# Splitting the chunk triangular solve into two staggered problem sets on Vector and GpSimd, with the surrounding FFN, output-projection and W-readout work rescheduled

A Trainium2 kernel in raw Bass, reviewed for correctness before it was run.

## The reference

~~~python
import numpy as np
import jax
import jax.numpy as jnp
def _softmax(x, axis=-1):
    return jax.nn.softmax(x, axis=axis)
def _gelu(x):
    return jax.nn.gelu(x, approximate=True)
def _silu(x):
    return jax.nn.silu(x)
def _sigmoid(x):
    return jax.nn.sigmoid(x)
def _layernorm(x, axis=-1, eps=1e-05):
    m = jnp.mean(x, axis=axis, keepdims=True)
    v = jnp.var(x, axis=axis, keepdims=True)
    return (x - m) / jnp.sqrt(v + eps)
def _scatter_add(tgt, idx, src, axis=0):
    return tgt.at[idx].add(src)
def _segment_sum(src, seg, n):
    return jax.ops.segment_sum(src, seg, n)
kernel_name = 'mk_prb_d1_jaxref_r4_e2b38f'
def setup_inputs(seed: int=0):
    np.random.seed(seed)
    _w = jnp.asarray
    def _L0_attn_setup():
        import jax, jax.numpy as jnp
        import numpy as np
        B, L, D, H = (2, 512, 512, 16)
        DH = D // H
        EPS = 1e-05
        def _delta_rule(q, k, v, beta):
            def step(S, inp):
                qt, kt, vt, bt = inp
                v_pred = jnp.einsum('bhk,bhkv->bhv', kt, S)
                delta = (vt - v_pred) * bt[..., None]
                S = S + kt[..., None] * delta[:, :, None, :]
                ot = jnp.einsum('bhk,bhkv->bhv', qt, S)
                return (S, ot)
            xs = (q.transpose(2, 0, 1, 3), k.transpose(2, 0, 1, 3), v.transpose(2, 0, 1, 3), beta.transpose(2, 0, 1))
            S0 = jnp.zeros(q.shape[:2] + (q.shape[-1], v.shape[-1]), q.dtype)
            _, o = jax.lax.scan(step, S0, xs)
            return o.transpose(1, 2, 0, 3)
        key = jax.random.key(seed)
        ks = jax.random.split(key, 6)
        s = 0.02
        return {'hidden_states': jax.random.normal(ks[0], (B, L, D), jnp.float32), 'Wq': jax.random.normal(ks[1], (D, D), jnp.float32) * s, 'Wk': jax.random.normal(ks[2], (D, D), jnp.float32) * s, 'Wv': jax.random.normal(ks[3], (D, D), jnp.float32) * s, 'Wb': jax.random.normal(ks[4], (D, H), jnp.float32) * s, 'o_norm_weight': jnp.ones((DH,), jnp.float32), 'Wo': jax.random.normal(ks[5], (D, D), jnp.float32) * s}
    _L0_attn_in = _L0_attn_setup()
    def _L0_ffn_setup():
        import jax, jax.numpy as jnp
        import numpy as np
        B, S, H, I = (1, 64, 512, 1536)
        def _quantized_matmul(x, w, scale):
            wq = w.astype(jnp.float8_e4m3fn).astype(x.dtype)
            y = jnp.einsum('bsi,io->bso', x, wq)
            return y * scale
        key = jax.random.key(seed)
        ks = jax.random.split(key, 7)
        return {'x': jax.random.normal(ks[0], (B, S, H), dtype=jnp.float32), 'gate_w': jax.random.normal(ks[1], (H, I), dtype=jnp.float32) * 0.02, 'up_w': jax.random.normal(ks[2], (H, I), dtype=jnp.float32) * 0.02, 'down_w': jax.random.normal(ks[3], (I, H), dtype=jnp.float32) * 0.02, 'gate_scale': jax.random.uniform(ks[4], (I,), dtype=jnp.float32, minval=0.5, maxval=1.5), 'up_scale': jax.random.uniform(ks[5], (I,), dtype=jnp.float32, minval=0.5, maxval=1.5), 'down_scale': jax.random.uniform(ks[6], (H,), dtype=jnp.float32, minval=0.5, maxval=1.5)}
    _L0_ffn_in = _L0_ffn_setup()
    _d = {'L0_attn_hidden_states': _L0_attn_in['hidden_states'], 'L0_attn_Wq': _L0_attn_in['Wq'], 'L0_attn_Wk': _L0_attn_in['Wk'], 'L0_attn_Wv': _L0_attn_in['Wv'], 'L0_attn_Wb': _L0_attn_in['Wb'], 'L0_attn_o_norm_weight': _L0_attn_in['o_norm_weight'], 'L0_attn_Wo': _L0_attn_in['Wo'], 'L0_ffn_gate_w': _L0_ffn_in['gate_w'], 'L0_ffn_up_w': _L0_ffn_in['up_w'], 'L0_ffn_down_w': _L0_ffn_in['down_w'], 'L0_ffn_gate_scale': _L0_ffn_in['gate_scale'], 'L0_ffn_up_scale': _L0_ffn_in['up_scale'], 'L0_ffn_down_scale': _L0_ffn_in['down_scale']}
    _x0 = _d['L0_attn_hidden_states']
    _d['L0_attn_hidden_states'] = jax.random.normal(jax.random.fold_in(jax.random.key(seed), 1), (2, 4096, 512), dtype=_x0.dtype)
    del _x0
    return _d
def reference(L0_attn_hidden_states, L0_attn_Wq, L0_attn_Wk, L0_attn_Wv, L0_attn_Wb, L0_attn_o_norm_weight, L0_attn_Wo, L0_ffn_gate_w, L0_ffn_up_w, L0_ffn_down_w, L0_ffn_gate_scale, L0_ffn_up_scale, L0_ffn_down_scale):
    def _L0_attn_ref(hidden_states, Wq, Wk, Wv, Wb, o_norm_weight, Wo):
        import jax, jax.numpy as jnp
        import numpy as np
        B, L, D, H = (2, 512, 512, 16)
        DH = D // H
        EPS = 1e-05
        def _delta_rule(q, k, v, beta):
            def step(S, inp):
                qt, kt, vt, bt = inp
                v_pred = jnp.einsum('bhk,bhkv->bhv', kt, S)
                delta = (vt - v_pred) * bt[..., None]
                S = S + kt[..., None] * delta[:, :, None, :]
                ot = jnp.einsum('bhk,bhkv->bhv', qt, S)
                return (S, ot)
            xs = (q.transpose(2, 0, 1, 3), k.transpose(2, 0, 1, 3), v.transpose(2, 0, 1, 3), beta.transpose(2, 0, 1))
            S0 = jnp.zeros(q.shape[:2] + (q.shape[-1], v.shape[-1]), q.dtype)
            _, o = jax.lax.scan(step, S0, xs)
            return o.transpose(1, 2, 0, 3)
        b, l, d = hidden_states.shape
        h = Wb.shape[1]
        dh = d // h
        q = hidden_states @ Wq
        k = hidden_states @ Wk
        v = jax.nn.silu(hidden_states @ Wv)
        def heads(x):
            return x.reshape(b, l, h, dh).transpose(0, 2, 1, 3)
        q, k, v = (heads(q), heads(k), heads(v))
        def l2n(x):
            n = jnp.sqrt(jnp.sum(x * x, axis=-1, keepdims=True))
            return x / jnp.maximum(n, 1e-12)
        q, k = (l2n(q), l2n(k))
        q = q * dh ** (-0.5)
        beta = jax.nn.sigmoid(hidden_states @ Wb).transpose(0, 2, 1)
        o = _delta_rule(q, k, v, beta)
        o = o.transpose(0, 2, 1, 3)
        o = o * jax.lax.rsqrt(jnp.mean(o * o, axis=-1, keepdims=True) + EPS)
        o = o * o_norm_weight
        return o.reshape(b, l, d) @ Wo
    def _L0_ffn_ref(x, gate_w, up_w, down_w, gate_scale, up_scale, down_scale):
        import jax, jax.numpy as jnp
        import numpy as np
        B, S, H, I = (1, 64, 512, 1536)
        def _quantized_matmul(x, w, scale):
            wq = w.astype(jnp.float8_e4m3fn).astype(x.dtype)
            y = jnp.einsum('bsi,io->bso', x, wq)
            return y * scale
        gate = jax.nn.silu(_quantized_matmul(x, gate_w, gate_scale))
        up = _quantized_matmul(x, up_w, up_scale)
        fuse = gate * up
        return _quantized_matmul(fuse, down_w, down_scale)
    x = L0_attn_hidden_states
    xn = _layernorm(x, axis=-1)
    x = x + _L0_attn_ref(xn, L0_attn_Wq, L0_attn_Wk, L0_attn_Wv, L0_attn_Wb, L0_attn_o_norm_weight, L0_attn_Wo) + _L0_ffn_ref(xn, L0_ffn_gate_w, L0_ffn_up_w, L0_ffn_down_w, L0_ffn_gate_scale, L0_ffn_up_scale, L0_ffn_down_scale)
    return x
_drawn_inputs = setup_inputs
def setup_inputs(seed=0):
    import zlib
    import numpy as np
    out = dict(_drawn_inputs(seed))
    spreads = {'L0_attn_o_norm_weight': (1.0, 0.2)}
    factors = {}
    for name, (base, spread) in spreads.items():
        noise = np.random.default_rng([zlib.crc32(name.encode()), seed]).standard_normal(out[name].shape)
        drawn = base * np.exp(spread * noise) if base else spread * noise
        out[name] = jnp.asarray(drawn.astype(out[name].dtype))
    for name, factor in factors.items():
        out[name] = (out[name] * factor).astype(out[name].dtype)
    return out
~~~

## The kernel before

This version passed the check below.

Parts that the change does not touch are left out, as marked.

~~~python
import concourse.bass as bass
from concourse import mybir
from contextlib import ExitStack
BATCH, LENGTH, DM = 2, 4096, 512
HEADS, DH = 16, 32
INNER = 1536
P = 128
SPAN_B = 256
SPANS = LENGTH // SPAN_B
TOK = BATCH * SPAN_B
TILES = TOK // P
CHUNK = 32
STEPS = SPAN_B // CHUNK
BC = BATCH * STEPS
QUADS = P // DH
MS = HEADS // QUADS
KT_ = DM // P
IC = INNER // P
LN_EPS = O_EPS = 1e-05
JOB_K, JOB_V, JOB_B, JOB_Q, JOB_WO, JOB_DN = 0, 4, 8, 9, 21, 41
PROJECTIONS = 13
XT_BANKS = [1, 2, 3, 1]
DENSE, XT_FIRST = 49, 4
DONE_XT = 44
TILED = 32
DONE_UW, DONE_CHAIN = 8, 16
V_STEPS, P_STEPS = 98, 61
FUSE_RING = 4
SPLIT = 11
LOW_FIRST = 3
OUT_AT = {7: 0, 9: 1, 11: 2, 14: 3}
FUSE_AT = {3: 3, 18: 4, 22: 5, 26: 6, 30: 7}
NEWTONS = 3
def gate_up_job(half):
    return 13 + half if half < 8 else 17 + half
def done_dense(job):
    return job if job < JOB_DN + 3 else DENSE - 1
def delta_block_kernel(nc: bass.Bass, x: bass.AP, wq: bass.AP, wk: bass.AP, wv: bass.AP, wb: bass.AP,
                       onw: bass.AP, wo: bass.AP, gate_w: bass.AP, up_w: bass.AP, down_w: bass.AP,
                       gate_s: bass.AP, up_s: bass.AP, down_s: bass.AP, out: bass.AP):
    F32, F16, BF16, I32 = mybir.dt.float32, mybir.dt.float16, mybir.dt.bfloat16, mybir.dt.int32
    ALU = mybir.AluOpType
    ACT = mybir.ActivationFunctionType
    AX = mybir.AxisListType.X
    x_v = x.rearrange("b (i h p) d -> b i p h d", h=2, p=P)
    out_v = out.rearrange("b (i h p) d -> b i p h d", h=2, p=P)
    ctx = ExitStack()
    with ctx:
        def sb(name, shape, dt=F32):
            return ctx.enter_context(nc.sbuf_tensor(name, shape, dt))
        def sem(name):
            return ctx.enter_context(nc.semaphore(name))
        w_hi = sb("w_hi", [P, KT_, 3 * DM + P], F16)
        w_lo = sb("w_lo", [P, KT_, 3 * DM + P], F16)
        wo_hi = sb("wo_hi", [P, MS, DM], F16)
        wo_lo = sb("wo_lo", [P, MS, DM], F16)
        wgu = sb("wgu", [P, KT_, 2 * INNER], F16)
        wd = sb("wd", [P, IC, DM], BF16)
        xs = sb("xs", [P, 2, TILES, DM])
        xt_hi = sb("xt_hi", [P, KT_, TOK], F16)
        xt_lo = sb("xt_lo", [P, KT_, TOK], F16)
        f_hi = sb("f_hi", [P, IC, TOK], F16)
        f_lo = sb("f_lo", [P, IC, TOK], F16)
        sg = sb("sg", [P, 2, TOK])
        fuse = sb("fuse", [P, FUSE_RING, TOK])
        kpv = sb("kpv", [P, 3, MS * BC * DH])
        qt = sb("qt", [P, MS * BC, DH])
        kq = sb("kq", [P, MS * BC, 2, CHUNK])
        at = sb("at", [P, 2048])
        mt = sb("mt", [P, 2048])
        outer_v = sb("outer_v", [P, 512])
        outer_p = sb("outer_p", [P, 256])
        state = sb("state", [P, BATCH, MS, DH])
        bt = sb("bt", [P, BC, CHUNK])
        tb = sb("tb", [P, MS, BC])
        beta = sb("beta", [P, MS * BC])
# ... lines 77 to 83 left out
        ident = sb("ident", [P, P])
        causal = sb("causal", [P, CHUNK])
        ones = sb("ones", [P, 1])
        neg_half = sb("neg_half", [P, MS * BC])
# ... lines 88 to 104 left out
        D = [ctx.enter_context(nc.psum_tensor(f"D{b}", [P, 512], F32)) for b in range(4)]
        T = [ctx.enter_context(nc.psum_tensor(f"T{b}", [P, 512], F32)) for b in range(4)]
# ... lines 107 to 154 left out
        def _(sp):
# ... lines 156 to 163 left out
            for h in range(QUADS):
                sp.dma_start(onw4[32 * h:32 * h + 32, :], onw.rearrange("(d o) -> d o", o=1), allow_slow_non_contiguous=True).then_inc(small_loaded, 16)
            sp.dma_start(gs[:, :], gate_s.rearrange("(c p) -> p c", p=P), allow_slow_non_contiguous=True).then_inc(small_loaded, 16)
            sp.dma_start(us[:, :], up_s.rearrange("(c p) -> p c", p=P), allow_slow_non_contiguous=True).then_inc(small_loaded, 16)
            sp.dma_start(ds_row[:, :], down_s.partition_broadcast(P)).then_inc(small_loaded, 16)
            for n in range(12):
# ... lines 170 to 206 left out
        def _(pe):
            def quads(out, lhs, rhs, start=True, stop=True):
                for h in range(QUADS):
                    s = slice(32 * h, 32 * h + 32)
# ... lines 211 to 237 left out
            def two_spans(it):
                for par in range(2):
                    def since(per_span, n=0):
                        return at_span(it, par, per_span, n)
                    def take(job):
                        before = job - 4
                        if before < 0:
                            pe.wait_ge(*((dn_ready, since(TILES)) if job == 0 else (xt_lo_ready, since(TILES, TILES))))
                        elif before < JOB_V:
                            pe.wait_ge(k_raw, since(MS, before + 1))
# ... lines 248 to 255 left out
                        else:
                            half = before - (PROJECTIONS if before < JOB_WO else PROJECTIONS + TILES)
                            pe.wait_ge(f_ready if half % 2 else sg_ready, since(IC, half // 2 + 1))
                        return job % 4
                    pe.wait_ge(xt_lo_ready, since(TILES, TILES))
# ... lines 261 to 280 left out
                    def gram(g):
                        pe.wait_ge(kq_ready, since(MS, g // 2 + 1))
                        if g < 4:
                            pe.wait_ge(qs_ready if g < 2 else o_ready, since(STEPS))
                        else:
                            pe.wait_ge(p_ready, since(8, g - 3))
                        pe.nop(nofuse=True)
                        for n in range(8):
                            both = kq_flat.rearrange("p (n t) -> p n t", t=2 * CHUNK)[:, 8 * g + n, :]
                            last = quads(T[g % 4][:, 64 * n:64 * n + 64], both[:, 0:CHUNK], both)
                        last.then_inc(tiled_done, 1)
                    for g in range(8):
                        gram(g)
# ... lines 294 to 300 left out
                    for g in range(8):
                        pe.wait_ge(tt_ready, since(2, g // 4 + 1))
                        pe.wait_ge(*((u_ready, since(8, g - 3)) if g >= 4 else (p_ready, since(8, g + 5))))
                        pe.nop(nofuse=True)
                        for n in range(8):
                            pc = 8 * g + n
                            last = quads(T[g % 4][:, 64 * n:64 * n + 64], tt[:, pc, :], kpv[:, 0:3:2, pc * DH:(pc + 1) * DH])
                        last.then_inc(tiled_done, 1)
                        gate_up(16 + g)
                    def down(j, part):
# ... lines 311 to 319 left out
                    for c in range(STEPS):
                        if c == 0:
                            pe.wait_ge(w_ready, since(8, 8))
                        pe.wait_ge(s_ready, since(STEPS, c))
                        pe.wait_ge(*((qs_ready, since(STEPS, c - 1)) if c >= 2 else (u_ready, since(8, 8))))
                        pe.nop(nofuse=True)
                        for b in range(BATCH):
                            for m in range(MS):
                                n, pc = b * MS + m, m * BC + b * STEPS + c
                                last = quads(T[c % 2][:, 64 * n:64 * n + 64], state[:, b, m, :],
                                             kq_flat[:, 64 * pc:64 * pc + 64])
                        last.then_inc(tiled_done, 1)
                        if c % 2 == 0:
                            take(JOB_DN + c // 2)
# ... lines 334 to 338 left out
                        for b in range(BATCH):
                            for m in range(MS):
                                n, pc = b * MS + m, m * BC + b * STEPS + c
                                last = quads(T[2 + c % 2][:, 64 * n:64 * n + 64], vt[:, pc, :],
                                             kpv[:, 0:2, pc * DH:(pc + 1) * DH])
                        last.then_inc(tiled_done, 1)
                        down(c // 2, 2 * (c % 2) + 1)
                        if c == STEPS - 2:
                            for j in range(TILES):
                                pe.wait_ge(xn_ready, since(TILES, TILES + j + 1))
                                pe.wait_ge(*((dn_ready, since(TILES, j + 1)) if j < 3 else (xt_lo_ready, since(TILES, TILES + 1))))
                                transpose_xn(j, XT_BANKS[j])
            two_spans(0)
# ... lines 352 to 359 left out
        def _(act):
# ... lines 361 to 388 left out
            def two_spans(it):
                for par in range(2):
# ... lines 391 to 417 left out
                    def copy_u(g):
                        act.wait_ge(w_ready, since(8, g + 1))
                        nc.scalar.activation(vt[:, 8 * g:8 * g + 8, :],
                                             T[g % 4][:, :].rearrange("p (n a d) -> p n a d", n=8, a=2)[:, :, 1, :],
# ... lines 422 to 444 left out
        def _(pool):
            nc.gpsimd.memset(ident[:, :], 0.0).then_inc(consts, 1)
            pool.wait_ge(consts, 1)
            nc.gpsimd.affine_select(out=ident[:, :], in_=ident[:, :], compare_op=ALU.not_equal, fill=1.0, base=0,
                                    pattern=[[-1, P]], channel_multiplier=1).then_inc(consts, 1)
# ... lines 450 to 452 left out
            nc.gpsimd.memset(sq_acc, 0.0)
            nc.gpsimd.memset(causal[:, :], 1.0).then_inc(consts, 1)
            pool.wait_ge(consts, 3)
            for h in range(QUADS):
                c = causal[32 * h:32 * h + 32, :]
                nc.gpsimd.affine_select(out=c, in_=c, compare_op=ALU.is_ge, fill=0.0, base=0,
                                        pattern=[[1, CHUNK]], channel_multiplier=-1).then_inc(consts, 1)
                pool.wait_ge(consts, 4 + h)
            pool.wait_ge(var_ready, 1)
            nc.gpsimd.tensor_tensor(rstd[:, :], var_e[:, :], neg_half[:, 0:TILES], ALU.pow).then_inc(rstd_ready, 1)
            pool.wait_ge(amax_ready, 5)
            nc.gpsimd.partition_all_reduce(amax_all[:, :], amax[:, :], P, bass.bass_isa.ReduceOp.absmax).then_inc(amax_summed, 1)
            for n in range(8):
                acc = sq_acc[:, (n % 2) * INNER:(n % 2 + 1) * INNER]
                pool.wait_ge(sq_ready, n + 1)
                if n:
                    pool.wait_ge(sq_added, n)
                nc.gpsimd.tensor_tensor(acc, acc, vt_flat[:, 0:INNER], ALU.add).then_inc(sq_added, 1)
            pool.wait_ge(bound2_ready, 1)
            nc.gpsimd.tensor_tensor(b_b[:, :], b_a[:, :], pos_half[:, :], ALU.pow).then_inc(bound_ready, 1)
            pool.wait_ge(ffn_ready, 1)
            def inverse_root(x, y, step, after_last):
                for n in range(NEWTONS):
                    if n:
                        after_last()
                    step(nc.gpsimd.tensor_tensor(newton[:, :], y, y, ALU.mult))
                    after_last()
                    step(nc.gpsimd.tensor_tensor(newton[:, :], newton[:, :], x, ALU.mult))
                    after_last()
                    step(nc.gpsimd.tensor_scalar(newton[:, :], newton[:, :], -0.5, 1.5, ALU.mult, ALU.add))
                    after_last()
                    last = nc.gpsimd.tensor_tensor(y, y, newton[:, :], ALU.mult)
                    if n < NEWTONS - 1:
                        step(last)
                return last
            def o_norm(it, par, step, after_last):
                pool.wait_ge(sso_ready, at_span(it, par, 1, 1))
                inverse_root(sso[:, :], ro[:, :], step, after_last).then_inc(ro_ready, 1)
            def o_low(it, par):
                pool.wait_ge(ohi_ready, at_span(it, par, 1, 1))
                nc.gpsimd.tensor_tensor(o_lo, o_t, o_hi, ALU.subtract).then_inc(olo_ready, 1)
            def two_spans(it):
                for par in range(2):
                    def since(per_span, n=0):
                        return at_span(it, par, per_span, n)
                    steps = [0]
                    def step(ins):
                        ins.then_inc(p_step, 1)
                        steps[0] += 1
                    def after_last():
                        pool.wait_ge(p_step, since(P_STEPS, steps[0]))
                        pool.nop(nofuse=True)
                    o_norm(it, par, step, after_last)
                    pool.wait_ge(ssk_ready, since(1, 1))
                    inverse_root(ssk[:, :], rk[:, :], step, after_last).then_inc(rk_ready, 1)
                    o_low(it, par)
                    def low_part(ic):
                        pool.wait_ge(fhi_ready, since(IC, ic + 1))
                        pool.nop(nofuse=True)
                        nc.gpsimd.tensor_tensor(f_lo[:, ic, :], fuse[:, ic % FUSE_RING, :], f_hi[:, ic, :],
                                                ALU.subtract).then_inc(flo_ready, 1)
                    pool.wait_ge(q_sq, since(MS, MS))
                    pool.wait_ge(kq_ready, since(MS, MS))
                    pool.nop(nofuse=True)
                    nc.gpsimd.memset(t_flat, 0.0).then_inc(zero_ready, 1)
                    for ic in range(LOW_FIRST):
                        low_part(ic)
                    pool.wait_ge(diag_ready, since(1, 1))
                    pool.wait_ge(m_ready, since(2, 2))
                    pool.nop(nofuse=True)
                    for j in range(SPLIT, CHUNK - 1):
                        rows, cols = CHUNK - 1 - j, j + 1 - SPLIT
                        shape = [P, 2, rows, cols]
                        tmp = outer_p[:, 0:2 * rows * cols].rearrange("p (g i c) -> p g i c", g=2, c=cols)
                        if j > SPLIT:
                            after_last()
                        step(nc.gpsimd.tensor_tensor(tmp, m_prob[:, :, j, j + 1:].unsqueeze(3).to_broadcast(shape),
                                                     t_prob[:, :, j, SPLIT:j + 1].unsqueeze(2).to_broadcast(shape), ALU.mult))
                        after_last()
                        rest = t_prob[:, :, j + 1:, SPLIT:j + 1]
                        ins = nc.gpsimd.tensor_tensor(rest, rest, tmp, ALU.subtract)
                        if j < CHUNK - 2:
                            step(ins)
                        else:
                            ins.then_inc(t_ready, 1)
                    for ic in range(LOW_FIRST, IC):
                        low_part(ic)
                    assert steps[0] == P_STEPS, steps
                    def add_down(j):
                        pool.wait_ge(dn_ready, since(TILES, j + 1))
                        pool.nop(nofuse=True)
                        nc.gpsimd.tensor_tensor(xs[:, par, j, :], xs[:, par, j, :], fuse[:, j % 2, :], ALU.add).then_inc(acc_ready, 1)
                    pool.wait_ge(var_ready, since(1, 2))
                    nc.gpsimd.tensor_tensor(rstd[:, :], var_e[:, :], neg_half[:, 0:TILES], ALU.pow).then_inc(rstd_ready, 1)
                    for j in range(TILES):
                        add_down(j)
            two_spans(0)
            with pool.Fori(1, SPANS // 2) as it:
                two_spans(it)
            count = [0]
            def last_step(ins):
                ins.then_inc(p_step, 1)
                count[0] += 1
            def after_last():
                pool.wait_ge(p_step, P_STEPS * SPANS + count[0])
            o_norm(SPANS // 2, 0, last_step, after_last)
            o_low(SPANS // 2, 0)
        @block.vector
        def _(dve):
            def layer_norm_stats(j, par):
                return nc.vector.bn_stats(stats[:, j, :], xs[:, par, j, :])
            def layer_norm_apply(j, par):
                return nc.vector.tensor_scalar(xn[:, j, :], xs[:, par, j, :], mv[:, j, 0:1], rstd[:, j:j + 1],
                                               ALU.subtract, ALU.mult)
            def low_xt(j, bank):
                nc.vector.tensor_tensor(xt_lo[:, :, j * P:(j + 1) * P], D[bank][:, :].rearrange("p (k n) -> p k n", k=KT_),
                                        xt_hi[:, :, j * P:(j + 1) * P], ALU.subtract).then_inc(xt_lo_ready, 1)
            done = [0]
            def one(ins):
                ins.then_inc(set_v, 1)
                done[0] += 1
                dve.wait_ge(set_v, done[0])
            dve.wait_ge(x_loaded, 32)
            for j in range(TILES):
# ... lines 577 to 583 left out
            for j in range(TILES):
                dve.wait_ge(xt_hi_ready, j + 1)
                low_xt(j, XT_BANKS[j])
            flat = lambda t: t[:, :, :].rearrange("p n d -> p (n d)")
            one(nc.vector.memset(w_hi[:, :, 3 * DM:], 0.0))
            one(nc.vector.memset(w_lo[:, :, 3 * DM:], 0.0))
# ... lines 590 to 592 left out
            for n, src in enumerate((flat(qt), flat(kt), flat(vt), wb_raw[:, :, :].rearrange("p k c -> p (k c)"), flat(pt))):
                dve.wait_ge(w_loaded[n], 16)
                nc.vector.tensor_reduce(amax[:, n:n + 1], src, AX, ALU.max, apply_absolute_value=True).then_inc(amax_ready, 1)
            dve.wait_ge(amax_summed, 1)
            one(nc.vector.tensor_scalar(amax_all[:, :], amax_all[:, :], 2.0 ** -100, None, ALU.max))
            one(nc.vector.tensor_scalar(amax_e[:, :].bitcast(I32), amax_all[:, :].bitcast(I32), 0x7F800000, None, ALU.bitwise_and))
            one(nc.vector.tensor_scalar(w_scale[:, :].bitcast(I32), amax_e[:, :].bitcast(I32), -1.0, float((254 + 13) << 23),
                                        ALU.mult, ALU.add))
            one(nc.vector.tensor_scalar(w_inv[:, :].bitcast(I32), amax_e[:, :].bitcast(I32), float(13 << 23), None, ALU.subtract))
            one(nc.vector.tensor_scalar(q_scale[:, :], w_inv[:, 0:1], float(DH) ** -0.5, None, ALU.mult))
            nc.vector.tensor_scalar(w_inv[:, 3:4], w_inv[:, 3:4], 0.5, None, ALU.mult).then_inc(scales_ready, 1)
# ... lines 604 to 607 left out
            for k in range(KT_):
                ins = nc.vector.scalar_tensor_tensor(wb_out(w_lo)[:, k], wb_in[:, k], w_scale[:, 3:4], wb_out(w_hi)[:, k],
                                                     ALU.mult, ALU.subtract)
            ins.then_inc(proj_ready, 1)
            for n, src in enumerate((qt, kt, vt)):
                dve.wait_ge(hi_ready, n + 1)
                nc.vector.scalar_tensor_tensor(w_lo[:, :, n * DM:(n + 1) * DM],
                                               flat(src).rearrange("p (k c) -> p k c", k=KT_), w_scale[:, n:n + 1],
                                               w_hi[:, :, n * DM:(n + 1) * DM], ALU.mult, ALU.subtract).then_inc(proj_ready, 1)
            dve.wait_ge(hi_ready, 4)
            nc.vector.scalar_tensor_tensor(wo_lo[:, :, :], flat(pt).rearrange("p (k c) -> p k c", k=KT_), w_scale[:, 4:5],
                                           wo_hi[:, :, :], ALU.mult, ALU.subtract).then_inc(proj_ready, 1)
            dve.wait_ge(proj_ready, 5)
            def round_piece(n):
# ... lines 622 to 627 left out
            for n in range(8):
                w, c = round_piece(n)
                nc.vector.tensor_tensor(wgu[:, n // 2, (n % 2) * INNER:(n % 2 + 1) * INNER], w, c, ALU.subtract).then_inc(wgu_ready, 1)
                dve.wait_ge(wgu_ready, n + 1)
            dve.wait_ge(norms_full, 1)
# ... lines 633 to 643 left out
            for n in range(8, 12):
                w, c = round_piece(n)
                one(nc.vector.tensor_tensor(w, w, c, ALU.subtract))
                for i in range(3):
                    ic = 3 * (n - 8) + i
                    ins = nc.vector.tensor_scalar(wd[:, ic, :], w[:, i * DM:(i + 1) * DM], row_inv[:, ic:ic + 1], None, ALU.mult)
                ins.then_inc(wd_ready, 1)
                dve.wait_ge(wd_ready, n - 7)
            one(nc.vector.memset(state[:, :, :, :], 0.0))
# ... lines 653 to 661 left out
            def root_guess(x, y):
                return nc.vector.tensor_scalar(y.bitcast(I32), x.bitcast(I32), -0.5, float(0x5F3759DF), ALU.mult, ALU.add)
            def o_sums(it, par, after, step):
                dve.wait_ge(o_sq, at_span(it, par, 1, 1))
                after(step(nc.vector.tensor_reduce(sso[:, :], pt[:, :, :], AX, ALU.add)))
# ... lines 667 to 672 left out
            def two_spans(it):
                for par in range(2):
                    def since(per_span, n=0):
                        return at_span(it, par, per_span, n)
                    steps = [0]
                    def step(ins):
                        ins.then_inc(v_step, 1)
                        steps[0] += 1
                        return steps[0]
                    def after(n):
                        dve.wait_ge(v_step, since(V_STEPS, n))
                    def full(job):
                        dve.wait_ge(dense_done, since(DENSE, XT_FIRST + done_dense(job) + 1))
# ... lines 686 to 691 left out
                    def to_width(m, side):
                        src = (kt, qt)[side]
                        ins = nc.vector.transpose(kq[:, m * BC:(m + 1) * BC, side, :], group(src, m).rearrange("p (n d) -> p n d", d=DH))
                        if side:
                            ins.then_inc(kq_ready, 1)
                    def q_sum(m):
                        dve.wait_ge(q_sq, since(MS, m + 1))
# ... lines 699 to 701 left out
                    to_tokens(JOB_K + 1, group(kt, 1), k_raw)
                    o_sums(it, par, after, step)
                    to_tokens(JOB_K + 2, group(kt, 2), k_raw)
                    to_tokens(JOB_K + 3, group(kt, 3), k_raw)
                    n = o_scale(it, par, step)
                    dve.wait_ge(k_sq, since(1, 1))
                    k_sum = step(nc.vector.tensor_reduce(ssk[:, :], at[:, :].rearrange("p (n d) -> p n d", d=DH), AX, ALU.add))
                    after(k_sum)
                    k_sum = step(nc.vector.tensor_scalar(ssk[:, :], ssk[:, :], 1e-24, None, ALU.max))
                    after(k_sum)
                    root_guess(ssk[:, :], rk[:, :]).then_inc(ssk_ready, 1)
                    to_tokens(JOB_V + 0, group(vt, 0), v_raw)
                    nc.vector.transpose(kq_flat[:, 0:2048], o_tok).then_inc(ot_ready, 1)
                    for m in range(1, MS):
                        to_tokens(JOB_V + m, group(vt, m), v_raw)
                    dve.wait_ge(rk_ready, since(1, 1))
                    n = step(nc.vector.scalar_tensor_tensor(kt[:, :, :], kt[:, :, :], w_inv[:, 1:2], per_token(rk), ALU.mult, ALU.mult))
                    to_tokens(JOB_B, bt[:, :, :].rearrange("p c q -> p (c q)"), b_raw)
                    after(n)
                    dve.wait_ge(olo_ready, since(1, 1))
                    for m in range(MS):
                        to_width(m, 0)
                    dve.wait_ge(tb_ready, since(1, 1))
                    step(nc.vector.tensor_scalar(beta[:, :], tb[:, :, :].rearrange("p m c -> p (m c)"), 0.5, 0.5, ALU.mult, ALU.add))
                    for m in range(MS):
                        to_tokens(JOB_Q + m, group(qt, m), q_raw)
                        dve.wait_ge(q_raw, since(MS, m + 1))
                        to_width(m, 1)
                        if m:
                            q_sum(m - 1)
                    q_sum(MS - 1)
                    after(steps[0])
                    step(nc.vector.tensor_scalar(ssq[:, :], ssq[:, :], 1e-24, O_EPS, ALU.max, ALU.mult))
                    def fuse_tile(ic):
                        bank = full(gate_up_job(2 * ic + 1))
                        dve.wait_ge(sg_ready, since(IC, ic + 1))
                        dve.wait_ge(flo_ready, since(IC, max(0, ic + 1 - FUSE_RING)))
                        nc.vector.scalar_tensor_tensor(fuse[:, ic % FUSE_RING, :], D[bank][:, :], usf[:, ic:ic + 1], sg[:, ic % 2, :],
                                                       ALU.mult, ALU.mult).then_inc(f_ready, 1)
                    def read_gram(g):
                        dve.wait_ge(tiled_done, since(TILED, g + 1))
                        both = T[g % 4][:, :].rearrange("p (n a t) -> p n a t", n=8, a=2)
                        n0 = 8 * (g % 4)
                        step(nc.vector.tensor_tensor(a_nat[:, g // 4, n0:n0 + 8, :], both[:, :, 0, :],
                                                     beta[:, 8 * g:8 * g + 8].unsqueeze(2).to_broadcast([P, 8, CHUNK]), ALU.mult))
                        nc.vector.tensor_tensor(pt[:, 8 * g:8 * g + 8, :], both[:, :, 1, :],
                                                causal[:, :].unsqueeze(1).to_broadcast([P, 8, CHUNK]), ALU.mult).then_inc(p_ready, 1)
                    def by_problem(s):
                        after(steps[0])
                        nc.vector.transpose(m_prob[:, s], a_nat[:, s].rearrange("p n j -> p j n")).then_inc(m_ready, 1)
                    def solve_step(j):
                        rows, cols = CHUNK - 1 - j, min(j + 1, SPLIT)
                        shape = [P, 2, rows, cols]
                        tmp = outer_v[:, 0:2 * rows * cols].rearrange("p (g i c) -> p g i c", g=2, c=cols)
                        after(steps[0])
                        n = step(nc.vector.tensor_tensor(tmp, m_prob[:, :, j, j + 1:].unsqueeze(3).to_broadcast(shape),
                                                         t_prob[:, :, j, 0:cols].unsqueeze(2).to_broadcast(shape), ALU.mult))
                        after(n)
                        rest = t_prob[:, :, j + 1:, 0:cols]
                        step(nc.vector.tensor_tensor(rest, rest, tmp, ALU.subtract))
                    def t_transposed(s):
                        nc.vector.transpose(tt[:, 32 * s:32 * s + 32, :].rearrange("p n t -> p t n"), t_prob[:, s]).then_inc(tt_ready, 1)
                    def add_out(j):
                        bank = full(JOB_WO + j)
                        y = xs[:, 1 - par, j, :]
                        nc.vector.scalar_tensor_tensor(y, D[bank][:, :], w_inv[:, 4:5], y, ALU.mult, ALU.add).then_inc(wo_added, 1)
                    for g in range(8):
                        read_gram(g)
                        if g == 3:
                            dve.wait_ge(zero_ready, since(1, 1))
                            for s in range(2):
                                ins = nc.vector.transpose(t_flat[:, 1024 * s:1024 * (s + 1):CHUNK + 1], beta[:, 32 * s:32 * s + 32])
                            ins.then_inc(diag_ready, 1)
                        if g == 4:
                            by_problem(0)
                        if g in (2, 4, 6):
                            fuse_tile(g // 2 - 1)
                    by_problem(1)
                    dve.wait_ge(m_ready, since(2, 2))
                    dve.wait_ge(acc_ready, since(TILES, 0))
                    dve.wait_ge(diag_ready, since(1, 1))
                    for j in range(CHUNK - 1):
                        solve_step(j)
                        if j in OUT_AT:
                            add_out(OUT_AT[j])
                        if j in FUSE_AT:
                            fuse_tile(FUSE_AT[j])
                    after(steps[0])
                    dve.wait_ge(t_ready, since(1, 1))
                    t_transposed(0)
                    t_transposed(1)
                    for g in range(8):
                        dve.wait_ge(tiled_done, since(TILED, DONE_UW + g + 1))
                        nc.vector.transpose(kq[:, 8 * g:8 * g + 8, 0, :],
                                            T[g % 4][:, :].rearrange("p (n a d) -> p n a d", n=8, a=2)[:, :, 0, :]).then_inc(w_ready, 1)
                        if g in (2, 4, 6):
                            fuse_tile(7 + g // 2)
                    fuse_tile(IC - 1)
                    def read_down(j):
                        bank = full(JOB_DN + j)
                        if j == 0:
                            dve.wait_ge(flo_ready, since(IC, IC))
                        dve.wait_ge(acc_ready, since(TILES, max(0, j - 1)))
                        nc.vector.tensor_tensor(fuse[:, j % 2, :], D[bank][:, :], ds_row[:, :], ALU.mult).then_inc(dn_ready, 1)
                    for c in range(STEPS):
                        halves = lambda bank: bank[:, :].rearrange("p (b m a t) -> p b m a t", b=BATCH, m=MS, a=2)
                        blocks = lambda tmp: tmp[:, 0:256].rearrange("p (b m t) -> p b m t", b=BATCH, m=MS)
                        dve.wait_ge(tiled_done, since(TILED, DONE_CHAIN + 2 * c + 1))
                        nc.vector.transpose(blocks(outer_v), halves(T[c % 2])[:, :, :, 0, :]).then_inc(ws_read, 1)
                        if c == 0:
                            dve.wait_ge(u_ready, since(8, 8))
                        dve.wait_ge(ws_read, since(STEPS, c + 1))
                        u = u_v[:, :, c]
                        nc.vector.tensor_tensor(u, u, blocks(outer_v), ALU.subtract).then_inc(r_ready, 1)
                        if c == 0:
                            dve.wait_ge(x_loaded, since(32, 64))
                            dve.nop(nofuse=True)
                            step(layer_norm_stats(0, 1 - par))
                            step(layer_norm_stats(1, 1 - par))
                        elif c == 1:
                            step(layer_norm_stats(2, 1 - par))
                            step(layer_norm_stats(3, 1 - par))
                        elif c == 2:
                            after(steps[0])
                            dve.nop(nofuse=True)
                            for j in range(TILES):
                                step(nc.vector.bn_aggr(mv[:, j, :], stats[:, j, :]))
                            after(steps[0])
                            nc.vector.tensor_scalar(var_e[:, :], mv[:, :, 1], LN_EPS, None, ALU.add).then_inc(var_ready, 1)
                        elif c in (3, 4):
                            dve.wait_ge(rstd_ready, since(1, 2))
                            for j in (2 * c - 6, 2 * c - 5):
                                layer_norm_apply(j, 1 - par).then_inc(xn_ready, 1)
                        dve.wait_ge(tiled_done, since(TILED, DONE_CHAIN + 2 * c + 2))
                        n = step(nc.vector.transpose(blocks(outer_p), halves(T[2 + c % 2])[:, :, :, 0, :]))
                        after(n)
                        nc.vector.tensor_tensor(state[:, :, :, :], state[:, :, :, :], blocks(outer_p), ALU.add).then_inc(s_ready, 1)
                        dve.wait_ge(qs_ready, since(STEPS, c + 1))
                        nc.vector.tensor_tensor(ot_v[:, :, c], ot_v[:, :, c], halves(T[2 + c % 2])[:, :, :, 1, :],
# ... lines 841 to 847 left out
                    read_down(3)
                    assert steps[0] == V_STEPS, steps
            two_spans(0)
            with dve.Fori(1, SPANS // 2) as it:
                two_spans(it)
            o_by_token(SPANS // 2, 0)
            count = [0]
            def last_step(ins):
                ins.then_inc(v_step, 1)
                count[0] += 1
                return count[0]
            def last_after(n):
                dve.wait_ge(v_step, V_STEPS * SPANS + n)
            o_sums(SPANS // 2, 0, last_after, last_step)
            last_after(o_scale(SPANS // 2, 0, last_step))
            nc.vector.transpose(kq_flat[:, 0:2048], o_tok).then_inc(ot_ready, 1)
            dve.wait_ge(acc_ready, TILES * SPANS)
            for j in range(TILES):
                dve.wait_ge(dense_done, XT_FIRST + SPANS * DENSE + j + 1)
                y = xs[:, 1, j, :]
                nc.vector.scalar_tensor_tensor(y, D[j][:, :], w_inv[:, 4:5], y, ALU.mult, ALU.add).then_inc(wo_added, 1)
_INS = ['L0_attn_hidden_states', 'L0_attn_Wq', 'L0_attn_Wk', 'L0_attn_Wv', 'L0_attn_Wb', 'L0_attn_o_norm_weight',
        'L0_attn_Wo', 'L0_ffn_gate_w', 'L0_ffn_up_w', 'L0_ffn_down_w', 'L0_ffn_gate_scale', 'L0_ffn_up_scale',
        'L0_ffn_down_scale']
def kernel(**inputs):
# ... lines 873 to 878 left out
    for name in _INS:
        a = _np.ascontiguousarray(inputs[name])
        arrays[f"in_{name}_dram"] = a
        args.append(nc.dram_tensor(f"in_{name}_dram", a.shape, _mybir.dt.from_np(a.dtype), kind="ExternalInput").ap())
    out = nc.dram_tensor("out_0_dram", (BATCH, LENGTH, DM), _mybir.dt.float32, kind="ExternalOutput").ap()
# ... lines 884 to 887 left out
~~~

## The change

The triangular solve that builds T ran on both problem sets at once, after all eight gram groups had been read. The new version starts set 0 as soon as its four gram groups are in, and runs set 1 `LEAD = 8` steps behind. One set's products and subtractions then fill the other's dependency waits. T for set 0 is transposed early, so the tensor engine can begin the U/W products, and Vector the first W readouts, while set 1 is still being solved. The FFN fuse tiles, low parts and output additions are placed at new points of the longer loop.

~~~diff
--- before.py
+++ after.py
@@ -23,14 +23,17 @@
 DENSE, XT_FIRST = 49, 4
 DONE_XT = 44
 TILED = 32
 DONE_UW, DONE_CHAIN = 8, 16
-V_STEPS, P_STEPS = 98, 61
+V_STEPS, P_STEPS = 160, 100
 FUSE_RING = 4
 SPLIT = 11
-LOW_FIRST = 3
-OUT_AT = {7: 0, 9: 1, 11: 2, 14: 3}
-FUSE_AT = {3: 3, 18: 4, 22: 5, 26: 6, 30: 7}
+LOW_FIRST = 4
+LOW_AT = {18: 1, 30: 2}
+LEAD = 8
+OUT_AT = {10: 0, 12: 1, 14: 2, 17: 3}
+FUSE_AT = {8: 3, 20: 4, 24: 5, 28: 6, 32: 7}
+W_AT = {34: 0, 36: 1, 38: 2}
 NEWTONS = 3
 def gate_up_job(half):
     return 13 + half if half < 8 else 17 + half
 def done_dense(job):
@@ -514,28 +517,33 @@
                     pool.wait_ge(q_sq, since(MS, MS))
                     pool.wait_ge(kq_ready, since(MS, MS))
                     pool.nop(nofuse=True)
                     nc.gpsimd.memset(t_flat, 0.0).then_inc(zero_ready, 1)
-                    for ic in range(LOW_FIRST):
-                        low_part(ic)
+                    low_part(0)
                     pool.wait_ge(diag_ready, since(1, 1))
-                    pool.wait_ge(m_ready, since(2, 2))
-                    pool.nop(nofuse=True)
-                    for j in range(SPLIT, CHUNK - 1):
-                        rows, cols = CHUNK - 1 - j, j + 1 - SPLIT
-                        shape = [P, 2, rows, cols]
-                        tmp = outer_p[:, 0:2 * rows * cols].rearrange("p (g i c) -> p g i c", g=2, c=cols)
-                        if j > SPLIT:
+                    for s in range(2):
+                        pool.wait_ge(m_ready, since(2, s + 1))
+                        pool.nop(nofuse=True)
+                        for j in range(SPLIT, CHUNK - 1):
+                            rows, cols = CHUNK - 1 - j, j + 1 - SPLIT
+                            shape = [P, rows, cols]
+                            tmp = outer_p[:, 0:rows * cols].rearrange("p (i c) -> p i c", c=cols)
+                            if j > SPLIT:
+                                after_last()
+                            step(nc.gpsimd.tensor_tensor(tmp, m_prob[:, s, j, j + 1:].unsqueeze(2).to_broadcast(shape),
+                                                         t_prob[:, s, j, SPLIT:j + 1].unsqueeze(1).to_broadcast(shape), ALU.mult))
                             after_last()
-                        step(nc.gpsimd.tensor_tensor(tmp, m_prob[:, :, j, j + 1:].unsqueeze(3).to_broadcast(shape),
-                                                     t_prob[:, :, j, SPLIT:j + 1].unsqueeze(2).to_broadcast(shape), ALU.mult))
-                        after_last()
-                        rest = t_prob[:, :, j + 1:, SPLIT:j + 1]
-                        ins = nc.gpsimd.tensor_tensor(rest, rest, tmp, ALU.subtract)
-                        if j < CHUNK - 2:
-                            step(ins)
-                        else:
-                            ins.then_inc(t_ready, 1)
+                            rest = t_prob[:, s, j + 1:, SPLIT:j + 1]
+                            ins = nc.gpsimd.tensor_tensor(rest, rest, tmp, ALU.subtract)
+                            if j < CHUNK - 2:
+                                step(ins)
+                            else:
+                                ins.then_inc(t_ready, 1)
+                            if s == 0 and j in LOW_AT:
+                                low_part(LOW_AT[j])
+                        if s == 0:
+                            for ic in range(1 + len(LOW_AT), LOW_FIRST):
+                                low_part(ic)
                     for ic in range(LOW_FIRST, IC):
                         low_part(ic)
                     assert steps[0] == P_STEPS, steps
                     def add_down(j):
@@ -748,53 +756,72 @@
                                                 causal[:, :].unsqueeze(1).to_broadcast([P, 8, CHUNK]), ALU.mult).then_inc(p_ready, 1)
                     def by_problem(s):
                         after(steps[0])
                         nc.vector.transpose(m_prob[:, s], a_nat[:, s].rearrange("p n j -> p j n")).then_inc(m_ready, 1)
-                    def solve_step(j):
-                        rows, cols = CHUNK - 1 - j, min(j + 1, SPLIT)
-                        shape = [P, 2, rows, cols]
-                        tmp = outer_v[:, 0:2 * rows * cols].rearrange("p (g i c) -> p g i c", g=2, c=cols)
-                        after(steps[0])
-                        n = step(nc.vector.tensor_tensor(tmp, m_prob[:, :, j, j + 1:].unsqueeze(3).to_broadcast(shape),
-                                                         t_prob[:, :, j, 0:cols].unsqueeze(2).to_broadcast(shape), ALU.mult))
-                        after(n)
-                        rest = t_prob[:, :, j + 1:, 0:cols]
-                        step(nc.vector.tensor_tensor(rest, rest, tmp, ALU.subtract))
+                    solved = [0, 0]
+                    columns = lambda j: (CHUNK - 1 - j, min(j + 1, SPLIT))
+                    def row_products(s, j):
+                        shape = [P, *columns(j)]
+                        tmp = outer_v[:, 256 * s:256 * s + shape[1] * shape[2]].rearrange("p (i c) -> p i c", c=shape[2])
+                        after(solved[s])
+                        solved[s] = step(nc.vector.tensor_tensor(tmp, m_prob[:, s, j, j + 1:].unsqueeze(2).to_broadcast(shape),
+                                                                 t_prob[:, s, j, 0:shape[2]].unsqueeze(1).to_broadcast(shape), ALU.mult))
+                    def off_rows(s, j):
+                        rows, cols = columns(j)
+                        tmp = outer_v[:, 256 * s:256 * s + rows * cols].rearrange("p (i c) -> p i c", c=cols)
+                        rest = t_prob[:, s, j + 1:, 0:cols]
+                        after(solved[s])
+                        solved[s] = step(nc.vector.tensor_tensor(rest, rest, tmp, ALU.subtract))
+                    def solve_steps(j0, j1):
+                        for j in range(j0, j1):
+                            row_products(0, j)
+                            off_rows(0, j)
                     def t_transposed(s):
+                        after(solved[s])
+                        dve.wait_ge(t_ready, since(2, s + 1))
                         nc.vector.transpose(tt[:, 32 * s:32 * s + 32, :].rearrange("p n t -> p t n"), t_prob[:, s]).then_inc(tt_ready, 1)
+                    def read_w(g):
+                        dve.wait_ge(tiled_done, since(TILED, DONE_UW + g + 1))
+                        nc.vector.transpose(kq[:, 8 * g:8 * g + 8, 0, :],
+                                            T[g % 4][:, :].rearrange("p (n a d) -> p n a d", n=8, a=2)[:, :, 0, :]).then_inc(w_ready, 1)
                     def add_out(j):
                         bank = full(JOB_WO + j)
                         y = xs[:, 1 - par, j, :]
                         nc.vector.scalar_tensor_tensor(y, D[bank][:, :], w_inv[:, 4:5], y, ALU.mult, ALU.add).then_inc(wo_added, 1)
                     for g in range(8):
                         read_gram(g)
+                        if g in (2, 4, 6):
+                            fuse_tile(g // 2 - 1)
                         if g == 3:
                             dve.wait_ge(zero_ready, since(1, 1))
                             for s in range(2):
                                 ins = nc.vector.transpose(t_flat[:, 1024 * s:1024 * (s + 1):CHUNK + 1], beta[:, 32 * s:32 * s + 32])
                             ins.then_inc(diag_ready, 1)
-                        if g == 4:
                             by_problem(0)
-                        if g in (2, 4, 6):
-                            fuse_tile(g // 2 - 1)
+                            dve.wait_ge(diag_ready, since(1, 1))
+                            dve.wait_ge(m_ready, since(2, 1))
+                        if g > 3:
+                            solve_steps(LEAD * (g - 4) // 4, LEAD * (g - 3) // 4)
                     by_problem(1)
+                    dve.wait_ge(acc_ready, since(TILES, 0))
                     dve.wait_ge(m_ready, since(2, 2))
-                    dve.wait_ge(acc_ready, since(TILES, 0))
-                    dve.wait_ge(diag_ready, since(1, 1))
-                    for j in range(CHUNK - 1):
-                        solve_step(j)
+                    for j in range(LEAD, CHUNK - 1 + LEAD):
+                        sets = [(s, j - s * LEAD) for s in range(2) if j - s * LEAD < CHUNK - 1]
+                        for s, i in sets:
+                            row_products(s, i)
+                        for s, i in sets:
+                            off_rows(s, i)
                         if j in OUT_AT:
                             add_out(OUT_AT[j])
                         if j in FUSE_AT:
                             fuse_tile(FUSE_AT[j])
-                    after(steps[0])
-                    dve.wait_ge(t_ready, since(1, 1))
-                    t_transposed(0)
+                        if j == CHUNK - 1:
+                            t_transposed(0)
+                        if j in W_AT:
+                            read_w(W_AT[j])
                     t_transposed(1)
-                    for g in range(8):
-                        dve.wait_ge(tiled_done, since(TILED, DONE_UW + g + 1))
-                        nc.vector.transpose(kq[:, 8 * g:8 * g + 8, 0, :],
-                                            T[g % 4][:, :].rearrange("p (n a d) -> p n a d", n=8, a=2)[:, :, 0, :]).then_inc(w_ready, 1)
+                    for g in range(len(W_AT), 8):
+                        read_w(g)
                         if g in (2, 4, 6):
                             fuse_tile(7 + g // 2)
                     fuse_tile(IC - 1)
                     def read_down(j):
~~~

## The check

The check is the build for the chip, then a run in the instruction-level simulator with its race detector on. The run must end, and the outputs must be finite and agree with the reference within bounds. The ways it can end:

A. it passes
B. a data race: two accesses to the same memory (SBUF, PSUM or DRAM) that nothing orders, a PSUM bank conflict among them
C. a semaphore race: a wait that different increments can meet, or an increment or clear that is not ordered with a wait and can change what the wait sees
D. deadlock or hang: instructions wait on each other for ever, whether the build finds the cycle, the simulator stops, or the run times out
E. NaN or inf turns up in an output or on the way
F. wrong values: finite, but they differ from the reference by more than the check allows
G. a read of memory that was never written or still holds another tile's data, or an access out of bounds
H. the build refuses the kernel: no space, an operand or instruction that the hardware rules do not allow, or a check of the builder such as low-precision accumulation
I. the chip stops the program with an error

## The review, before the run

**Step counts.** The Vector solve goes from 31·2 = 62 steps to 124, so 98 + 62 = 160 = `V_STEPS`. On GpSimd the two inverse roots give 22. Each set gives 20·2 − 1 = 39, so 22 + 78 = 100 = `P_STEPS`. Both asserts hold.

**Scratch.** `outer_v[:, 256 * s:...]` needs at most 21·11 = 231 of 256 columns, at j = 10. GpSimd's `outer_p` needs at most 110. In `outer_v` the sets do not overlap.

**Solve ordering on Vector.** `row_products` and `off_rows` both wait on `solved[s]`, which covers row j of T and reuse of `tmp`. Set 0 starts after `diag_ready` and `m_ready` 1. `by_problem(0)` follows `read_gram(3)`, the last gram of set 0. Loop j = 8..38 covers set 0 steps 8–30 and set 1 steps 0–30. Vector keeps columns 0–10 and GpSimd columns 11 and up, so their T writes are disjoint.

**t_ready.** It now rises twice per span, and `t_transposed` waits `since(2, s + 1)`. Safe.

**GpSimd scratch between sets.** At s = 1, j = SPLIT nothing waits for the last subtraction of set 0, which reads `outer_p`, before `outer_p` is rewritten. This is write-after-read on one engine and the same partitions. By the Trainium skill's "GPSIMD Engine Reference", each core serves its own 16 partitions of every instruction and moves to the next only when its share is done. A low-part instruction also lies between. Low risk.

**GpSimd low parts.** The order is 0; 1 after j = 18; 2 after j = 30; 3 between sets; then 4–11. Vector's `flo_ready` waits for fuse tiles 4–7 need 1–4, and these are supplied without a cycle.

**Early W readout.** `read_w(0)` at j = 34 needs U/W group 0, hence `tt_ready` 1, given at j = 31. Gate/up half 17 waits `f_ready` 7 (tile 6, j = 28). Half 19 waits `f_ready` 8 (tile 7, j = 32). Both come before they are needed.

**Fuse tiles: the place to trust least.** Every span must call `fuse_tile` for ic 0..11, because each call gives the only increment of `f_ready`.
- The gram loop calls tiles 0, 1, 2.
- `FUSE_AT = {8: 3, 20: 4, 24: 5, 28: 6, 32: 7}` calls 3–7.
- The tail is now `for g in range(len(W_AT), 8)`, which is g = 3..7, with `if g in (2, 4, 6): fuse_tile(7 + g // 2)`. Only g = 4 and g = 6 fire, giving tiles 9 and 10.
- `fuse_tile(IC - 1)` calls 11.

Tile 8 was called at g = 2. That readout moved into the solve loop through `W_AT`, where `read_w` carries no fuse tile. So tile 8 is never produced, and `f_ready` rises 11 times per span instead of 12. No assert counts this, since `fuse_tile` does not use `step`.

**Consequence in the first span.** Tiles 9, 10 and 11 still run. Their `flo_ready` needs of 6, 7 and 8 are met, and the PE waits `f_ready` 9 and 10 for halves 21 and 23 are met by the shifted counts. The bank, `sg` and `fuse` ring reuse still looks ordered, so no race shows first.

Then `f_ready` stops at 11. In `take`, job `JOB_DN + 3` = 44 has before = 40 and half = 23, so PE waits `f_ready` for `since(IC, 12)`, which never arrives. The scalar engine's twelfth high part, in lines left out, presumably waits for the same count. In that case `fhi_ready` stays at 11, `low_part(11)` blocks GpSimd, and Vector cannot get past `read_down(0)`, which waits for `flo_ready` `since(IC, IC)`. No later increment can release them, because Vector is the only producer and is itself blocked. The stale slot that high part 8 would read never reaches an output.

**Numerics.** The arithmetic per element is unchanged.

Chances: A 2, B 6, C 1, D 86, E 1, F 2, G 1, H 1, I 0.

Forecast: D

## The result

The version failed with a data race.

~~~text
RaceCondition: Single-core race (core 0)
WRITE(outer_p) without proper synchronization with prior op READ(outer_p) which is Pool instruction #97, but this WRITE is only synchronized with Pool instructions through #96.
Prior Instruction I-8062 :  PL TensorTensor out=[dt.float32@qt_set+1003:[[2048, 128], [1, 20]]] in=[dt.float32@qt_set+1003:[[2048, 128], [1, 20]], dt.float32@outer_p_set:[[256, 128], [1, 20]]] op=AluOpType.subtract  update:S[t_ready]++1
Current Instruction I-8071 :  PL TensorTensor out=[dt.float32@outer_p_set:[[256, 128], [1, 20]]] in=[dt.float32@mt_set+1388:[[2048, 128], [1, 20]], dt.float32@qt_set+1387:[[2048, 128], [0, 20], [1, 1]]] op=AluOpType.mult  update:S[p_step]++1
~~~

## The repair

A later version passed the same check. Against the failing version:

~~~diff
--- before.py
+++ after.py
@@ -516,18 +516,20 @@
                                                 ALU.subtract).then_inc(flo_ready, 1)
                     pool.wait_ge(q_sq, since(MS, MS))
                     pool.wait_ge(kq_ready, since(MS, MS))
                     pool.nop(nofuse=True)
                     nc.gpsimd.memset(t_flat, 0.0).then_inc(zero_ready, 1)
                     low_part(0)
                     pool.wait_ge(diag_ready, since(1, 1))
                     for s in range(2):
                         pool.wait_ge(m_ready, since(2, s + 1))
+                        if s:
+                            pool.wait_ge(t_ready, since(2, 1))
                         pool.nop(nofuse=True)
                         for j in range(SPLIT, CHUNK - 1):
                             rows, cols = CHUNK - 1 - j, j + 1 - SPLIT
                             shape = [P, rows, cols]
                             tmp = outer_p[:, 0:rows * cols].rearrange("p (i c) -> p i c", c=cols)
                             if j > SPLIT:
                                 after_last()
                             step(nc.gpsimd.tensor_tensor(tmp, m_prob[:, s, j, j + 1:].unsqueeze(2).to_broadcast(shape),
                                                          t_prob[:, s, j, SPLIT:j + 1].unsqueeze(1).to_broadcast(shape), ALU.mult))
@@ -777,18 +779,20 @@
                             off_rows(0, j)
                     def t_transposed(s):
                         after(solved[s])
                         dve.wait_ge(t_ready, since(2, s + 1))
                         nc.vector.transpose(tt[:, 32 * s:32 * s + 32, :].rearrange("p n t -> p t n"), t_prob[:, s]).then_inc(tt_ready, 1)
                     def read_w(g):
                         dve.wait_ge(tiled_done, since(TILED, DONE_UW + g + 1))
                         nc.vector.transpose(kq[:, 8 * g:8 * g + 8, 0, :],
                                             T[g % 4][:, :].rearrange("p (n a d) -> p n a d", n=8, a=2)[:, :, 0, :]).then_inc(w_ready, 1)
+                        if g in (2, 4, 6):
+                            fuse_tile(7 + g // 2)
                     def add_out(j):
                         bank = full(JOB_WO + j)
                         y = xs[:, 1 - par, j, :]
                         nc.vector.scalar_tensor_tensor(y, D[bank][:, :], w_inv[:, 4:5], y, ALU.mult, ALU.add).then_inc(wo_added, 1)
                     for g in range(8):
                         read_gram(g)
                         if g in (2, 4, 6):
                             fuse_tile(g // 2 - 1)
                         if g == 3:
@@ -815,20 +819,18 @@
                         if j in FUSE_AT:
                             fuse_tile(FUSE_AT[j])
                         if j == CHUNK - 1:
                             t_transposed(0)
                         if j in W_AT:
                             read_w(W_AT[j])
                     t_transposed(1)
                     for g in range(len(W_AT), 8):
                         read_w(g)
-                        if g in (2, 4, 6):
-                            fuse_tile(7 + g // 2)
                     fuse_tile(IC - 1)
                     def read_down(j):
                         bank = full(JOB_DN + j)
                         if j == 0:
                             dve.wait_ge(flo_ready, since(IC, IC))
                         dve.wait_ge(acc_ready, since(TILES, max(0, j - 1)))
                         nc.vector.tensor_tensor(fuse[:, j % 2, :], D[bank][:, :], ds_row[:, :], ALU.mult).then_inc(dn_ready, 1)
                     for c in range(STEPS):
                         halves = lambda bank: bank[:, :].rearrange("p (b m a t) -> p b m a t", b=BATCH, m=MS, a=2)
~~~

## Which parts matter

Each of these was run through the same check:

- only the part of the repair at lines 525 to 525 (from `pool.nop(nofuse=True)`) of the failing version: deadlocked ("DeadlockException: Deadlock detected! / simulate(): machine quiescent with 27 timeline(s) still parked — deadlock: /   core 0 I-101: parked on SemWait { wait: SyncWait { sync_type: semaphore, id: 162, ant_name: Some("wo_added"), wait_mode: sem_ge_reg, wait_value: None, wait_reg: Some("SP_tmp_98") }, receive_overhead_ns: 0 }")
- only the part of the repair at lines 786 to 786 (from `def add_out(j):`) of the failing version: failed with a data race, as before
- only the part of the repair at lines 824 to 825 (from `if g in (2, 4, 6):`) of the failing version: failed with a data race, as before
- the repair without its part at lines 525 to 525 (from `pool.nop(nofuse=True)`) of the failing version: failed with a data race, as before
- the repair without its part at lines 786 to 786 (from `def add_out(j):`) of the failing version: deadlocked ("DeadlockException: Deadlock detected! / simulate(): machine quiescent with 35 timeline(s) still parked — deadlock: /   core 0 I-101: parked on SemWait { wait: SyncWait { sync_type: semaphore, id: 162, ant_name: Some("wo_added"), wait_mode: sem_ge_reg, wait_value: None, wait_reg: Some("SP_tmp_98") }, receive_overhead_ns: 0 }")
- the repair without its part at lines 824 to 825 (from `if g in (2, 4, 6):`) of the failing version: failed with a data race ("RaceCondition: Single-core race (core 0) / WRITE(fuse) without proper synchronization with prior op WRITE(fuse) which is DVE instruction #321, but this WRITE is only synchronized with DVE instructions through #318. / Prior Instruction I-10512 : DVE TensorScalarPtr wait:S[flo_ready]>=6 out=[dt.float32@fuse_set+512:[[2048, 128], [1, 512]]] in=[dt.float32@D0_set:[[512, 128], [1, 512]], dt.float32@usf_set+9:[[12, 128], [1, 1]], dt.float32@sg_set+512:[[1024, 128], [1, 512]]] op0=AluOpType.mult reverse0=False op1=AluOpType.mult reverse1=False apply_transpose=F")

## Why

**The fault.** In the failing version the GpSimd solve runs twice per span, `for s in range(2):`, and both sets put their products in the same scratch from column 0: `tmp = outer_p[:, 0:rows * cols]`. Inside one set each new product waits for the previous subtraction, through `if j > SPLIT:` and `after_last()`. The first trip of a set has no such wait.

The last subtraction of a set does not count in `p_step` either. It takes the branch `ins.then_inc(t_ready, 1)`. So when set 1 begins, no wait on GpSimd covers the last read of `outer_p` by set 0.

**The message matches by arithmetic.**
- The prior instruction writes T at offset 1003 = 31·32 + 11, with 20 elements. That is s = 0, j = 30: one row, 30 + 1 − 11 = 20 columns. It updates `t_ready`.
- The current instruction reads M at 1388 = 1024 + 11·32 + 12 and T at 1387 = 1024 + 11·32 + 11, and writes 20 elements of `outer_p`. That is s = 1, j = `SPLIT` = 11.
- "only synchronized with Pool instructions through #96" fits the `after_last()` in front of the last subtraction, which waits for the j = 30 product. The subtraction itself is #97.

Nothing between the two closes the gap. `m_ready` for set 1 comes from `by_problem(1)`, which Vector runs before it first waits on `t_ready`, in `t_transposed(0)` at j = 31. After j = 30, GpSimd runs `low_part(2)` and `low_part(3)`. Their `fhi_ready` counts 3 and 4 go back to fuse tiles 2 and 3, and Vector runs tile 3 at j = 8. None of these depends on the subtraction.

The old code computed both sets in one instruction, so the `t_ready` subtraction was the last use of `outer_p` by GpSimd in the span. The split put a second user after it.

**What removes the race.** `pool.wait_ge(t_ready, since(2, 1))` under `if s:`. The subtraction itself raises `t_ready`, so the new write is ordered after its completion; this orders the accesses and does not merely hide them. The repair without this part raced as before. With this part alone the race no longer appeared.

**A second, separate fault.** With that part alone the run deadlocked. The move of readouts 0 to 2 into `W_AT` left `if g in (2, 4, 6):` in a tail that starts at g = 3, so `fuse_tile(8)` was never called. `f_ready` then reaches 11 per span instead of 12.

In code order Vector passes `fuse_tile(IC - 1)` and enters the chain, where `read_down` for j = 0 waits for `flo_ready` 12. GpSimd's `low_part(11)`, the twelfth supplier, waits for `fhi_ready` 12. PE's `take(JOB_DN + 3)` in the chain waits for `f_ready` 12. In the lines printed, Vector is the only producer of `f_ready`, and it has no further fuse tile in that span.

The repair puts the call in `read_w` and deletes it from the tail. These two edits go together:
- Without the `read_w` part the run deadlocked.
- Without the deletion, tiles 9 and 10 are called twice, and the run raced on `fuse`, at the slot and `usf_set+9` of tile 9.

Neither edit touches the reported race: each alone raced as before. The race comes first because set 1's first product precedes `low_part(11)` in GpSimd's code.

**Not settled.** The deadlock text names only a waiter on `wo_added` with a register value. The lines of that waiter, and the scalar engine's, are left out, so which of the inner waits parks first is not shown.

## On a chip

Probably only the checker objects to the `outer_p` reuse: the Trainium skill's "GPSIMD Engine Reference" says each core serves its own 16 partitions and starts the next instruction only when its share of the previous one is done, and two low-part subtractions lie between. No run on a chip is shown. The missing fuse tile, a separate fault, would by the code leave its waiters stuck on a chip as well.

## The review in hindsight

The review looked straight at the fault and let it go: "At s = 1, j = SPLIT nothing waits for the last subtraction of set 0, which reads `outer_p`, before `outer_p` is rewritten", then "Low risk".

The step that went wrong was closing a missing wait with an argument about how the chip's cores run, when the check has a race detector that wants an ordering. The code showed what that needs. Within a set, the same engine on the same partitions takes `if j > SPLIT: after_last()` before it rewrites `tmp`. The last subtraction raises `t_ready` and not `p_step`, so no `p_step` wait in front of set 1's first product covers it. The low-part instruction cited as cover waits only on `fhi_ready`, which orders nothing on `outer_p`.

The count of fuse tiles was right: tile 8 is missing, and the run with only the GpSimd wait deadlocked. That fault is real but comes later in the span, so the forecast D named the second failure. Its "so no race shows first" rested on the bank, `sg` and `fuse` ring reuse and did not weigh the `outer_p` finding, which a run meets earlier.

## What to carry to other kernels

When one instruction over several sets is split into a loop over the sets, check the seam: the first write to shared scratch in set s + 1 against the last read in set s, even on one engine. A last instruction that signals a different semaphore from the rest of its chain is not counted by the chain's semaphore, so look for the wait that covers it. When calls move out of a loop, take along whatever hung on their trip numbers and count that it still happens exactly once. Removing one fault can uncover another, so place several findings in execution order.
